# A change to a kernel

A Trainium2 kernel in raw Bass. Each change is traced through the code before it is run; then its result is given, and at the end why.

## The inputs

From the reference program:

~~~python
kernel_name = 'mk_adj_ffn_d2_adj_r2_b73b27'
~~~

The reference program's inputs, by name, type and shape:

~~~text
x: float32 [512, 128]
adj: int32 [512, 512]
L0_gnn_h_neigh: float32 [512, 128]
L0_gnn_Wq: float32 [128, 128]
L0_gnn_bq: float32 [128]
L0_gnn_Wk: float32 [128, 128]
L0_gnn_bk: float32 [128]
L0_gnn_Wv: float32 [128, 128]
L0_gnn_bv: float32 [128]
L0_gnn_Wo: float32 [128, 128]
L0_gnn_bo: float32 [128]
L0_gnn_E: float32 [2, 128]
L0_ffn_W1: float32 [128, 512]
L0_ffn_b1: float32 [512]
L0_ffn_Wg: float32 [512, 8]
L0_ffn_bg: float32 [8]
L0_ffn_Wd: float32 [8, 512, 128]
L0_ffn_bd: float32 [8, 128]
L1_gnn_Wq: float32 [128, 128]
L1_gnn_Wk: float32 [128, 128]
L1_ffn_Wg: float32 [128, 8]
L1_ffn_bg: float32 [8]
L1_ffn_W1: float32 [8, 128, 512]
L1_ffn_b1: float32 [8, 512]
L1_ffn_W2: float32 [8, 512, 128]
L1_ffn_b2: float32 [8, 128]
~~~

## The kernel

This version passes the check below. Parts that the changes do not touch are left out, as marked.

~~~python
from contextlib import ExitStack
import concourse.bass as bass
from concourse import mybir
F32 = mybir.dt.float32
F32R = mybir.dt.float32r
BF16 = mybir.dt.bfloat16
I32 = mybir.dt.int32
U32 = mybir.dt.uint32
ALU = mybir.AluOpType
ACT = mybir.ActivationFunctionType
AX = mybir.AxisListType.X
P = 128
N = 512
T = N // P
D = 128
H = 8
# ... lines 17 to 19 left out
HID = 512
KT = HID // P
E = 8
EH = E // 2
LN_EPS = 1e-5
COS_EPS = 1e-4
# ... lines 26 to 28 left out
BLOCK = 32
# ... lines 30 to 43 left out
N_ROWS = _place(ROWS, [("bv", 2 * P), ("bo", D), ("bg0", E), ("bg1", E), ("iota", E)])
N_CHUNKS = 2 * KT + 2 * E
# ... lines 46 to 52 stand in the diff
PROJ = {"k0": 2, "k1": 3, "q0": 5, "k": 6, "q": 7}
PROJ_NO = {name: i for i, name in enumerate(PROJ)}
V_BANKS = [2, 3]
MT_BANKS = [4, 5, 7, 3]
# ... lines 57 to 63 stand in the diff
        def sem(name):
            return ctx.enter_context(nc.semaphore(name))
        ps = ctx.enter_context(nc.psum_tensor("ps", [P, 8, 512], F32))
        x_sb = sb("x_sb", [P, T, D])
# ... lines 68 to 74 stand in the diff
        w_lo = sb("w_lo", [P, SLOTS, 512], F32R)
        mask = sb("mask", [P, T, N], BF16)
        maskT = sb("maskT", [P, T, N], BF16)
        identb = sb("identb", [P, P], BF16)
        sel = sb("sel", [P, E, P], F32R)
# ... lines 80 to 83 left out
        big = sb("big", [P, 16, 512])
        h_hi = sb("h_hi", [P, KT, 512], F32R)
        h_lo = sb("h_lo", [P, KT, 512], F32R)
        xbo = sb("xbo", [P, T, D])
        x1 = sb("x1", [P, T, D])
        x2 = sb("x2", [P, T, D])
        x3 = sb("x3", [P, T, D])
        xf = sb("xf", [P, T, D])
        f_sb = sb("f_sb", [P, T, D + 2])
        xn = sb("xn", [P, T, D])
        xT = sb("xT", [P, N])
        xT_hi = sb("xT_hi", [P, N], F32R)
        xT_lo = sb("xT_lo", [P, N], F32R)
        attn = sb("attn", [P, T, D])
# ... lines 98 to 103 stand in the diff
        base = sb("base", [P, N_POWERS])
        root = sb("root", [P, N_POWERS])
# ... lines 106 to 109 left out
        rec = sb("rec", [P, 2 * H])
        logit = sb("logit", [P, T, E])
        top = sb("top", [P, T, E])
        topi = sb("topi", [P, T, E], U32)
        topf = sb("topf", [P, T, E])
# ... lines 115 to 121 stand in the diff
        ss = sb("ss", [P, T, 2])
# ... lines 123 to 130 stand in the diff
        proj_hi = h_hi[:, 0:2, :]
# ... lines 132 to 138 stand in the diff
            a, b = EARLY[name]
            w = (b - a) // n
            return early_sb[:, a + i * w:a + (i + 1) * w]
        def l_(name, i=0, n=1):
            a, b = LATE[name]
            w = (b - a) // n
            return late_sb[:, a + i * w:a + (i + 1) * w]
        def early_cols(first, last):
            return slice(EARLY[first][0], EARLY[last][1])
        def r_(name):
            return rows_sb[:, ROWS[name][0]:ROWS[name][1]]
        def tok(t):
            return slice(t * P, (t + 1) * P)
        ident = e_("ident")
        names = """ld_x ld_base ld_all ld_keys ld_wv ld_late ld_rows ld_bias st_out
            mask_made msg_made identb_made sel_made ln1 ln2 ln4 fr
# ... lines 155 to 170 stand in the diff
            old = c - SLOTS
            if old < 0:
                return
            if old < WD_CHUNKS:
                eng.wait_ge(S["gm2"], 2 * T)
            elif (old - WD_CHUNKS) % 2 == 0:
                eng.wait_ge(S["h_mm"], KT * ((old - WD_CHUNKS) // 2 + 1))
            else:
                eng.wait_ge(S["y_mm"], (old - WD_CHUNKS) // 2 + 1)
        @block.sync
        def _(sp):
            sp.dma_start(x_sb[:, :, :], x.rearrange("(t p) d -> p t d", p=P)).then_inc(S["ld_x"], 16)
            c = early_cols("e1", "wk0")
            sp.dma_start(early_sb[:, c], early[:, c]).then_inc(S["ld_keys"], 16)
            c = early_cols("ident", "wq0")
            sp.dma_start(early_sb[:, c], early[:, c]).then_inc(S["ld_base"], 16)
            c = early_cols("wk", "fb1")
            sp.dma_start(early_sb[:, c], early[:, c]).then_inc(S["ld_all"], 16)
# ... lines 189 to 191 left out
            sp.dma_start(early_sb[:, c], early[:, c]).then_inc(S["ld_wv"], 16)
            for t in range(1, T):
                sp.dma_start(adj_sb[:, t, :], adj_t[t]).then_inc(ld_adj[t], 16)
            def stack(dst, src, p):
                sp.dma_start(dst.bitcast(F32), src.bitcast(F32)).then_inc(stacked[p], 16)
            for p in range(1, PAIRS):
                for part_, blocks in ((proj_hi, (0, 2)), (proj_lo, (1,))):
                    sp.wait_ge(S["pr_hi" if part_ is proj_hi else "pr_lo"], PROJ_NO["k"] + 1)
                    sp.wait_ge(S["zeroed_k"], 1)
# ... lines 201 to 206 left out
                sp.wait_ge(S["pr_hi"], PROJ_NO["q"] + 1)
                for b in range(2):
                    stack(q_st[b * BLOCK:(b + 1) * BLOCK, p, :], proj_hi[src, 1, :], p)
# ... lines 210 to 216 stand in the diff
                    sp.wait_ge(S["split"], c - STAGES + 1)
                sp.dma_start(stage[:, c % STAGES, :], chunks[c]).then_inc(ld_stage[c % STAGES], 16)
        @block.gpsimd
        def _(pool):
            nc.gpsimd.memset(minus_half[:, :], -0.5)
            nc.gpsimd.memset(one_row[:, :], 1.0)
            nc.gpsimd.memset(k_st[0:3 * BLOCK, 2:H, :].bitcast(F32), 0.0).then_inc(S["zeroed_k"], 1)
# ... lines 224 to 227 left out
            nc.gpsimd.memset(wT_st[:, :].bitcast(F32), 0.0).then_inc(S["zeroed"], 1)
            def power(name):
                a, b = POWER[name]
                pool.wait_ge(S["power_in"], POWER_NO[name] + 1)
                nc.gpsimd.tensor_tensor(root[:, a:b], base[:, a:b], minus_half[:, 0:b - a], ALU.pow)\
                    .then_inc(S["power_out"], 1)
            def split(c):
                pool.wait_ge(ld_stage[c % STAGES], 16 * (c // STAGES + 1))
                chunk_free(pool, c)
                raw, hi, lo = stage[:, c % STAGES, :], w_hi[:, c % SLOTS, :], w_lo[:, c % SLOTS, :]
# ... lines 238 to 247 stand in the diff
            def add_part(e):
# ... lines 249 to 254 stand in the diff
                if c == 0:
                    pool.wait_ge(S["ld_late"], 16)
                    wg = l_("wg0").rearrange("p (k e) -> p k e", k=KT)
                    nc.gpsimd.tensor_scalar(wg_st[:, :, 0:E], wg, 1.0, 0.0, ALU.mult, ALU.add)\
                        .then_inc(S["wg_hi"], 1)
# ... lines 260 to 283 stand in the diff
                split(c)
            for e in range(2, E - 1):
                add_part(e)
        @block.scalar
        def _(act):
            act.dma_start(rows_sb[:, :], rows.partition_broadcast(P)).then_inc(S["ld_rows"], 16)
            act.wait_ge(S["zeroed"], 1)
            nc.scalar.activation(warm[:, :], minus_half[:, 0:1], ACT.Exp).then_inc(S["warmed"], 1)
            def key_ones(heads):
                b = slice(3 * BLOCK, 4 * BLOCK)
                col = slice(3 * BLOCK + heads.start, 3 * BLOCK + heads.stop)
                nc.scalar.copy(k_st[b, heads, :], ident[b, col].unsqueeze(2)
                               .to_broadcast([BLOCK, heads.stop - heads.start, N])).then_inc(S["ones_made"], 1)
# ... lines 297 to 315 left out
            for h in range(H):
# ... lines 317 to 326 left out
                if h == 4:
                    nc.scalar.copy(o_sb[:, :], ps[:, 7, :]).then_inc(S["o_copied"], 1)
            act.wait_ge(S["warmed"], 1)
            nc.scalar.activation(warm[:, :], warm[:, :], ACT.Gelu).then_inc(S["warmed"], 1)
            act.wait_ge(S["pv1"], 4)
            act.wait_ge(S["o_tr"], 1)
            for i in range(2):
                nc.scalar.copy(o_sb[:, half_cols(i)], ps[:, 7, half_cols(i)]).then_inc(S["o_copied"], 1)
            for i in range(2):
                act.wait_ge(S["at_tr"], i + 1)
                nc.scalar.copy(xT[:, half_cols(i)], ps[:, 2 + i, 0:2 * P]).then_inc(S["at_copied"], 1)
            for i in range(2):
                act.wait_ge(S["xT2_tr"], i + 1)
                nc.scalar.copy(xT[:, half_cols(i)], ps[:, i, 0:2 * P]).then_inc(S["xT2"], 1)
            for c in range(KT):
                act.wait_ge(S["h0_mm"], c + 1)
                nc.scalar.activation(hf[:, c, :], ps[:, 3 + c, :], ACT.Gelu,
                                     bias=e_("hb1", c, KT)).then_inc(S["h0_act"], 1)
            act.wait_ge(S["lg0_mm"], 1)
# ... lines 346 to 376 stand in the diff
                    act.wait_ge(S["h_mm"], i + 1)
                    if i >= KT:
                        act.wait_ge(S["h_lo_s"], i - KT + 1)
                    nc.scalar.activation(hf[:, c, :], ps[:, (c + 1) % 4, :], ACT.Gelu,
                                         bias=e_("fb1", i, E * KT)).then_inc(S["h_act"], 1)
            def broadcast_copy(e):
# ... lines 383 to 388 stand in the diff
            hidden(2)
            broadcast_copy(0)
# ... lines 391 to 395 left out
            for t in range(T):
                act.wait_ge(S["out_made"], t + 1)
                act.dma_start(out[tok(t), :], x3[:, t, :]).then_inc(S["st_out"], 16)
            act.wait_ge(S["st_out"], 16 * T)
        @block.vector
        def _(dve):
            steps = {"n": 0, "stats": 0}
            def then(ins):
                steps["n"] += 1
                ins.then_inc(S["chain_v"], 1)
                dve.wait_ge(S["chain_v"], steps["n"])
            def power(name):
                dve.wait_ge(S["power_out"], POWER_NO[name] + 1)
                return root[:, POWER[name][0]:POWER[name][1]]
            def statistics(src, tiles):
                for t in tiles:
                    last = nc.vector.bn_stats(out=stats[:, t, :], in_=src[:, t, :])
                last.then_inc(S["stat_made"], len(tiles))
                steps["stats"] += len(tiles)
            def variances(tiles, name):
                dve.wait_ge(S["stat_made"], steps["stats"])
                for t in tiles:
                    last = nc.vector.bn_aggr(out=mv[:, t, :], in_=stats[:, t, :])
                then(last)
                a, b = POWER[name]
                nc.vector.tensor_scalar(base[:, a:b], mv[:, tiles[0]:tiles[-1] + 1, 1], LN_EPS, None, ALU.add)\
                    .then_inc(S["power_in"], 1)
            def scaled(src, dst, tiles, name, done):
                rstd = power(name)
# ... lines 425 to 431 stand in the diff
            dve.wait_ge(S["ld_x"], 16)
            statistics(x_sb, range(T))
            variances(range(T), "ln1")
            dve.wait_ge(S["ld_keys"], 16)
            nc.vector.tensor_scalar(msgT[:, :], e_("hnT"), e_("e1"), None, ALU.add).then_inc(S["msg_made"], 1)
# ... lines 437 to 447 left out
            def row_max(p, i):
# ... lines 449 to 451 left out
                nc.vector.tensor_tensor_reduce(out=ps[:, n % 2, :], in0=ps[:, n % 2, :], in1=mask[:, t, :],
                                               scale=1.0, scalar=-3e38, op0=ALU.add, op1=ALU.max,
# ... lines 454 to 503 left out
            nc.vector.tensor_tensor(xbo[:, :, :], x_sb[:, :, :], r_("bo").unsqueeze(1).to_broadcast([P, T, D]),
                                    ALU.add)
# ... lines 506 to 511 stand in the diff
            for half in range(2):
                normalise(1, half, half)
            for i in range(2):
                dve.wait_ge(S["op_mm"], i + 1)
                nc.vector.tensor_tensor(x1[:, 2 * i:2 * i + 2, :], ps[:, 4 + i, 0:2 * P].rearrange(
                    "p (t d) -> p t d", t=2), xbo[:, 2 * i:2 * i + 2, :], ALU.add).then_inc(S["x1_made"], 1)
# ... lines 518 to 522 left out
            nc.vector.tensor_copy(den[:, 0:1], rec[:, 0:1]).then_inc(S["lone_made"], 1)
            for c in range(KT):
                dve.wait_ge(S["h0_act"], c + 1)
                nc.vector.tensor_copy(h_hi[:, c, :], hf[:, c, :]).then_inc(S["h0_hi"], 1)
                dve.wait_ge(S["h0_hi"], c + 1)
                nc.vector.tensor_tensor(h_lo[:, c, :], hf[:, c, :], h_hi[:, c, :], ALU.subtract)\
                    .then_inc(S["h0_lo"], 1)
            def logits_top(x_, bias, x_lo=None):
                then(nc.vector.tensor_tensor(logit[:, :, :], x_, bias.unsqueeze(1).to_broadcast([P, T, E]), ALU.add))
                if x_lo is not None:
                    then(nc.vector.tensor_tensor(logit[:, :, :], logit[:, :, :], x_lo, ALU.add))
                for t in range(T):
                    last = nc.vector.max(out=top[:, t, :], in_=logit[:, t, :])
                then(last)
# ... lines 537 to 541 left out
            dve.wait_ge(S["lg0_tr"], 1)
            lg = ps[:, 6, 0:2 * T * E].rearrange("p (t e) -> p t e", t=T)
            logits_top(lg[:, :, 0:E], r_("bg0"), lg[:, :, E:2 * E])
            nc.vector.tensor_tensor(prob[:, :, :], logit[:, :, :], top[:, :, 0:1].to_broadcast([P, T, E]),
                                    ALU.subtract).then_inc(S["lg0_shift"], 1)
# ... lines 547 to 549 left out
            then(nc.vector.reciprocal(prec[:, :], psum_[:, :]))
            for t in range(T):
                last = nc.vector.tensor_scalar(gate[:, t, 0:E], r_("iota"), topf[:, t, 0:1], prec[:, t:t + 1],
# ... lines 553 to 596 stand in the diff
                    dve.wait_ge(S["h_act"], i + 1)
                    if e >= 1:
                        dve.wait_ge(S["y_mm"], e)
                    nc.vector.tensor_copy(h_hi[:, c, :], hf[:, c, :]).then_inc(S["h_hi_s"], 1)
                    dve.wait_ge(S["h_hi_s"], i + 1)
# ... lines 602 to 609 stand in the diff
                dve.wait_ge(S["lg1_tanh"], 1)
                nc.vector.tensor_scalar(w01[:, :, 0], psum_[:, :], -0.5, 0.5, ALU.mult, ALU.add)
                then(nc.vector.tensor_scalar(w01[:, :, 1], psum_[:, :], 0.5, 0.5, ALU.mult, ALU.add))
                for t in range(T):
                    last = nc.vector.tensor_scalar(oh[:, t, :], r_("iota"), topf[:, t, 1:2], w01[:, t, 1:2],
                                                   ALU.is_equal, ALU.mult)
                    nc.vector.tensor_scalar(prob[:, t, :], r_("iota"), topf[:, t, 0:1], w01[:, t, 0:1],
                                            ALU.is_equal, ALU.mult)
                then(nc.vector.tensor_copy(den[:, 0:1], rec[:, 0:1]))
                for b in (0, BLOCK):
# ... lines 620 to 629 stand in the diff
                if e >= 3:
                    dve.wait_ge(S["acc_made"], e - 1)
                dst = acc[:, :] if e == 0 else part[:, e % 2, :]
                ins = nc.vector.tensor_tensor(dst, ps[:, 4 + e % 2, :], wb[:, e, :], ALU.mult)
                ins.then_inc(S["part_made"], 1)
                if e == 0:
                    dve.wait_ge(S["part_made"], 1)
                    nc.vector.tensor_copy(den[:, 0:1], rec[:, 0:1]).then_inc(S["acc_made"], 1)
# ... lines 638 to 652 left out
        def _(pe):
            def mm(out_, lhsT, rhs, start=True, stop=True):
# ... lines 655 to 661 stand in the diff
                pe.wait_ge(S["ld_rows"], 16)
                pe.wait_ge(S["zeroed"], 1)
# ... lines 664 to 805 left out
            def three_terms(out_, a_hi, a_lo, b_hi, b_lo, start, stop):
                mm(out_, a_hi, b_hi, start=start, stop=False)
# ... lines 808 to 845 stand in the diff
                    mm(ps[0:2 * E, 7, :], wg_st[:, k, :], h_hi[:, k, :], k == 0, False)
                    last = mm(ps[0:2 * E, 7, :], wg_st[:, k, :], h_lo[:, k, :], False, k == KT - 1)
                last.then_inc(S["lg0_mm"], 1)
            def logits_back(_):
                pe.wait_ge(S["lg0_copied"], 1)
                for t in range(T):
# ... lines 852 to 895 stand in the diff
                return (WD_CHUNKS + 2 * e + 1) % SLOTS
# ... lines 897 to 909 stand in the diff
                    pe.wait_ge(S["part_made"], e - 1)
                s = w2_slot(e)
                for c in range(KT):
                    pe.wait_ge(S["h_lo_s"], e * KT + c + 1)
                    last = three_terms(ps[:, 4 + e % 2, :], w_hi[:, s, tok(c)], w_lo[:, s, tok(c)], h_hi[:, c, :],
                                       h_lo[:, c, :], c == 0, c == KT - 1)
                last.then_inc(S["y_mm"], 1)
            def broadcast_weights(e):
# ... lines 918 to 933 stand in the diff
            pe.wait_ge(S["sel_made"], 1)
            broadcast_weights(0)
            broadcast_weights(1)
            expert_out(1)
            for e in range(3, E + 1):
                if e < E:
                    hidden(e)
# ... lines 941 to 948 stand in the diff
            pe.wait_ge(S["part_made"], E)
            for t in range(T):
                last = mm(ps[:, 6, tok(t)], part[:, (E - 1) % 2, tok(t)], ident, False, t == T - 1)
            last.then_inc(S["fin_mm"], 1)
def _layout(inputs):
# ... lines 954 to 972 left out
    sel = np.zeros((P, E, P), f)
    for e in range(E):
        sel[e, e] = sel[BLOCK + e, e] = 1.0
    early = {
# ... lines 977 to 991 left out
    late = {
# ... lines 993 to 999 left out
    rows = {
# ... lines 1001 to 1006 left out
    return {
        "x": g["x"],
        "adj": g["adj"],
# ... lines 1010 to 1016 stand in the diff
    import numpy as np
# ... lines 1018 to 1029 left out
~~~

## The check

Each version is built for the chip and then run in the instruction-level simulator with its race detector on. The run must end, and the outputs must be finite and agree with the reference within bounds. A version can fail by a data race, a semaphore race, a deadlock, NaN or inf, wrong values, a read of memory that it has not written, or a refusal by the build. The simulator fills memory that was never written with NaN and refuses most reads of bytes that still belong to an earlier tile.

## Change 1, to the kernel above

~~~diff
--- before.py
+++ after.py
@@ -46,7 +46,8 @@
 WD_CHUNKS = 2 * KT
 SLOTS = 12
 STAGES = 4
-POWERS = [("ln1", T), ("ln2a", 2), ("ln2b", 2), ("f0", 1), ("f1", 1), ("f2", 1), ("f3", 1), ("ln4", T)]
+POWERS = [("ln1", T), ("ln2a", 2), ("ln2b", 2), ("f0", 1), ("f1", 1), ("f2", 1), ("f3", 1),
+          ("ln4a", 2), ("ln4b", 2)]
 POWER = {}
 N_POWERS = _place(POWER, POWERS)
 POWER_NO = {name: i for i, (name, _) in enumerate(POWERS)}
@@ -57,7 +58,8 @@
 A_LEAD = 3
 STACK_DMAS = 9
 WARM0 = 10
-def build(nc, x, adj, early, late, rows, biases, chunks, out):
+EARLY_SPLITS = 5
+def build(nc, x, adj, early, late, rows, bd, b2, chunks, out):
     with ExitStack() as ctx:
         def sb(name, shape, dt=F32):
             return ctx.enter_context(nc.sbuf_tensor(name, shape, dt))
@@ -68,7 +70,8 @@
         early_sb = sb("early_sb", [P, N_EARLY])
         late_sb = sb("late_sb", [P, N_LATE])
         rows_sb = sb("rows_sb", [P, N_ROWS])
-        bias_sb = sb("bias_sb", [E, 2 * D])
+        b2_sb = sb("b2_sb", [E, D])
+        bd_st = sb("bd_st", [P, E * D], F32R)
         stage = sb("stage", [P, STAGES, 512])
         adj_sb = stage[:, :, :].bitcast(I32)
         w_hi = sb("w_hi", [P, SLOTS, 512], F32R)
@@ -98,6 +101,8 @@
         o_sb = sb("o_sb", [P, N])
         acc = o_sb
         part = sb("part", [P, 2, N])
+        bd_sb = part[0:2 * BLOCK, :, :].rearrange("p a b -> p (a b)")
+        idle = sb("idle", [P, P], BF16)
         squares = sb("squares", [P, 2 * T, D], BF16)
         stats = sb("stats", [P, T, 6])
         mv = sb("mv", [P, T, 2])
@@ -115,7 +120,6 @@
         prob = sb("prob", [P, T, E])
         psum_ = sb("psum_", [P, T])
         gate = sb("gate", [P, T, 64])
-        gateT = sb("gateT", [E, N])
         wT_st = sb("wT_st", [P, N], F32R)
         w01 = sb("w01", [P, T, 2])
         oh = sb("oh", [P, T, E])
@@ -123,8 +127,10 @@
         rs = sb("rs", [P, T, 2])
         prec = sb("prec", [P, T])
         warm = sb("warm", [P, 1])
+        wg1_st = sb("wg1_st", [P, 2 * E], F32R)
         wg_st = sb("wg_st", [P, KT, 2 * E], F32R)
         lgT = sb("lgT", [2 * E, N])
+        gateT = lgT[0:E, :]
         one_row = sb("one_row", [1, P])
         lone = sb("lone", [P, T])
         diag = xbo
@@ -132,7 +138,7 @@
         proj_lo = h_lo[:, 0:2, :]
         hf = big[:, 0:KT, :]
         prob2 = big[:, 0:T, :]
-        kqn = big[:, 4:6, :].rearrange("p a (b c) -> p (a b) c", c=2 * D)
+        kqn = big[:, 4, :].rearrange("p (b c) -> p b c", c=D)
         kqT = big[:, 6:8, :]
         wb = big[:, 8:16, :]
         def e_(name, i=0, n=1):
@@ -155,16 +161,17 @@
             pr_mm pr_hi pr_lo v_mm v_made xT1_tr xT1 mt_tr mt_made
             sa rowmax negm_made nm_tr nm_in sb_mm exp1 pv1 o_copied o_tr o_normed
             at_tr at_copied op_mm x1_made xT2_tr xT2 h0_mm h0_act h0_hi h0_lo lg0_mm lg0_shift lg0_exp gate0
-            g0_tr g0_copied bd_mm gm2 combined xbd_made
-            lone_made diag_made f_tr f_copied kq_mm kq_ss kq_max kq_root kq_normed kq_tr kq_copied at2_mm exp2 pv2 x3_made
+            gm2 combined xc_made
+            lone_made diag_made f_tr f_copied kq_mm q_copied kq_ss kq_max kq_root kq_normed kq_tr kq_copied at2_mm exp2 pv2 x3_made
             xT4_tr xT4_hi xT4_lo xT4 h_mm h_act h_hi_s h_lo_s y_mm lg1_mm lg1_d lg1_tanh gate1
             w_tr w_st wb_mm wb_made part_made acc_made fin_mm out_made
-            power_in power_out split wd_free w1_free w2_free chain_v chain_g pool_chain zeroed zeroed_k zeroed_w ones_made wg_hi wg_made lg0_copied lg0_tr warmed stat_made""".split()
+            power_in power_out split wd_free w1_free w2_free chain_v chain_g pool_chain zeroed zeroed_k zeroed_w ones_made wg_hi wg_made wg1_hi wg1_made bd_hi bd_made ld_bd lg1_copied lg1_tr fs_made lg0_copied lg0_tr warmed stat_made""".split()
         S = {n: sem(n) for n in names}
         ld_adj = [sem(f"ld_adj{t}") for t in range(T)]
         stacked = [sem(f"stacked{p}") for p in range(PAIRS)]
         ld_stage = [sem(f"ld_stage{i}") for i in range(STAGES)]
         block = ctx.enter_context(nc.Block())
+        old, new = slice(0, (T - 1) * P), slice((T - 1) * P, N)
         def half_cols(i):
             return slice(2 * i * P, 2 * (i + 1) * P)
         def chunk_free(eng, c):
@@ -210,7 +217,8 @@
                 sp.wait_ge(S["pr_lo"], PROJ_NO["q"] + 1)
                 stack(q_st[2 * BLOCK:3 * BLOCK, p, :], proj_lo[src, 1, :], p)
             sp.dma_start(late_sb[:, :], late).then_inc(S["ld_late"], 16)
-            sp.dma_start(bias_sb[:, :], biases).then_inc(S["ld_bias"], 16)
+            sp.dma_start(bd_sb, bd.partition_broadcast(2 * BLOCK)).then_inc(S["ld_bd"], 16)
+            sp.dma_start(b2_sb[:, :], b2).then_inc(S["ld_bias"], 16)
             sp.wait_ge(S["mask_made"], T)
             for c in range(N_CHUNKS):
                 if c >= STAGES:
@@ -238,10 +246,7 @@
                 nc.gpsimd.tensor_scalar(hi, raw, 1.0, 0.0, ALU.mult, ALU.add).then_inc(S["pool_chain"], 1)
                 pool.wait_ge(S["pool_chain"], c + 1)
                 nc.gpsimd.tensor_tensor(lo, raw, hi, ALU.subtract).then_inc(S["split"], 1)
-            pool.wait_ge(S["zeroed"], 1)
             def norms(t):
-                pool.wait_ge(S["kq_ss"], t + 1)
-                nc.gpsimd.tensor_scalar(rs[:, t, :], ss[:, t, :], COS_EPS ** 2, None, ALU.max).then_inc(S["kq_max"], 1)
                 pool.wait_ge(S["kq_max"], t + 1)
                 nc.gpsimd.tensor_tensor(rs[:, t, :], rs[:, t, :], minus_half[:, 0:2], ALU.pow)\
                     .then_inc(S["kq_root"], 1)
@@ -249,6 +254,7 @@
                 pool.wait_ge(S["part_made"], e + 1)
                 pool.wait_ge(S["acc_made"], e)
                 nc.gpsimd.tensor_tensor(acc[:, :], acc[:, :], part[:, e % 2, :], ALU.add).then_inc(S["acc_made"], 1)
+            pool.wait_ge(S["zeroed"], 1)
             power("ln1")
             for c in range(SLOTS):
                 split(c)
@@ -260,24 +266,25 @@
                     pool.wait_ge(S["wg_hi"], 1)
                     nc.gpsimd.tensor_tensor(wg_st[:, :, E:2 * E], wg, wg_st[:, :, 0:E], ALU.subtract)\
                         .then_inc(S["wg_made"], 1)
+                    nc.gpsimd.tensor_scalar(wg1_st[:, 0:E], l_("wg1"), 1.0, 0.0, ALU.mult, ALU.add)\
+                        .then_inc(S["wg1_hi"], 1)
+                    pool.wait_ge(S["wg1_hi"], 1)
+                    nc.gpsimd.tensor_tensor(wg1_st[:, E:2 * E], l_("wg1"), wg1_st[:, 0:E], ALU.subtract)\
+                        .then_inc(S["wg1_made"], 1)
             power("ln2a")
             power("ln2b")
             pool.wait_ge(S["lone_made"], 1)
             for t in range(T):
                 last = nc.gpsimd.tensor_tensor(diag[:, t, :], ident, lone[:, t:t + 1].to_broadcast([P, P]), ALU.mult)
             last.then_inc(S["diag_made"], 1)
-            power("f0")
-            power("f1")
-            norms(0)
-            power("f2")
-            norms(1)
-            power("f3")
-            norms(2)
-            norms(3)
-            for c in range(SLOTS, SLOTS + 4):
+            for t in range(T):
+                power(f"f{t}")
+                norms(t)
+            for c in range(SLOTS, SLOTS + EARLY_SPLITS):
                 split(c)
-            power("ln4")
-            for c in range(SLOTS + 4, N_CHUNKS - 2):
+            power("ln4a")
+            power("ln4b")
+            for c in range(SLOTS + EARLY_SPLITS, N_CHUNKS - 2):
                 split(c)
             add_part(1)
             for c in range(N_CHUNKS - 2, N_CHUNKS):
@@ -346,31 +353,45 @@
             nc.scalar.copy(lgT[:, :], ps[0:2 * E, 7, :]).then_inc(S["lg0_copied"], 1)
             act.wait_ge(S["lg0_shift"], 1)
             nc.scalar.activation(prob[:, :, :], prob[:, :, :], ACT.Exp).then_inc(S["lg0_exp"], 1)
-            for t in range(T):
+            def features_copy(t):
                 act.wait_ge(S["f_tr"], t + 1)
-                nc.scalar.copy(xT[:, tok(t)], ps[:, 4, 0:P]).then_inc(S["f_copied"], 1)
+                nc.scalar.copy(xT[:, tok(t)], ps[:, 7, 0:P]).then_inc(S["f_copied"], 1)
+            def lengths(t):
                 act.wait_ge(S["kq_mm"], t + 1)
                 for i in range(2):
                     last = nc.scalar.activation(squares[:, 2 * t + i, :], ps[:, 5, i * D:(i + 1) * D], ACT.Square,
                                                 accum_out=ss[:, t, i:i + 1])
                 last.then_inc(S["kq_ss"], 1)
+                nc.scalar.copy(kqT[:, 1, tok(t)], ps[:, 5, 2 * D:3 * D]).then_inc(S["q_copied"], 1)
+            def keys_normed(t):
                 act.wait_ge(S["kq_root"], t + 1)
-                for i in range(2):
-                    last = nc.scalar.activation(kqn[:, t, i * D:(i + 1) * D], ps[:, 5, i * D:(i + 1) * D], ACT.Copy,
-                                                scale=rs[:, t, i:i + 1])
-                last.then_inc(S["kq_normed"], 1)
+                nc.scalar.activation(kqn[:, t, :], ps[:, 5, 0:D], ACT.Copy, scale=rs[:, t, 0:1])\
+                    .then_inc(S["kq_normed"], 1)
                 act.wait_ge(S["kq_tr"], t + 1)
-                nc.scalar.copy(kqT[:, :, tok(t)], ps[:, 6, 0:2 * P].rearrange("p (a b) -> p a b", a=2))\
-                    .then_inc(S["kq_copied"], 1)
-            for j in range(T):
-                act.wait_ge(S["at2_mm"], j + 1)
-                nc.scalar.activation(prob2[:, j, :], ps[:, j, :], ACT.Exp).then_inc(S["exp2"], 1)
+                nc.scalar.copy(kqT[:, 0, tok(t)], ps[:, 6, 0:P]).then_inc(S["kq_copied"], 1)
+            def attend(i, j, bank, cols):
+                act.wait_ge(S["at2_mm"], i + 1)
+                nc.scalar.activation(prob2[:, j, cols], ps[:, bank, cols], ACT.Exp, scale=rs[:, j, 1:2])\
+                    .then_inc(S["exp2"], 1)
+            for t in range(T - 1):
+                features_copy(t)
+                lengths(t)
+                keys_normed(t)
+            t = T - 1
+            attend(0, 0, 2, old)
+            features_copy(t)
+            attend(1, 1, 3, old)
+            lengths(t)
+            attend(2, 2, 4, old)
+            keys_normed(t)
+            attend(3, t, 7, slice(0, N))
+            for j in range(t):
+                attend(4 + j, j, 2 + j, new)
             act.wait_ge(S["warmed"], 2)
             nc.scalar.activation(warm[:, :], warm[:, :], ACT.Gelu).then_inc(S["warmed"], 1)
-            act.wait_ge(S["xT4_tr"], 1)
-            nc.scalar.copy(xT_hi[:, :], ps[:, 0, :]).then_inc(S["xT4_hi"], 1)
-            act.wait_ge(S["xT4_lo"], 1)
-            nc.scalar.copy(xT[:, :], ps[:, 0, :]).then_inc(S["xT4"], 1)
+            for i in range(2):
+                act.wait_ge(S["xT4_tr"], i + 1)
+                nc.scalar.copy(xT_hi[:, half_cols(i)], ps[:, 4 + i, 0:2 * P]).then_inc(S["xT4_hi"], 1)
             def hidden(e):
                 for c in range(KT):
                     i = e * KT + c
@@ -383,6 +404,8 @@
                 act.wait_ge(S["wb_mm"], e + 1)
                 nc.scalar.copy(wb[:, e, :], ps[:, 6 + e % 2, :]).then_inc(S["wb_made"], 1)
             hidden(0)
+            act.wait_ge(S["lg1_mm"], 1)
+            nc.scalar.copy(lgT[:, :], ps[0:2 * E, 6, :]).then_inc(S["lg1_copied"], 1)
             act.wait_ge(S["lg1_d"], 1)
             nc.scalar.activation(psum_[:, :], psum_[:, :], ACT.Tanh, scale=0.5).then_inc(S["lg1_tanh"], 1)
             hidden(1)
@@ -425,7 +448,8 @@
                 for i, t in enumerate(tiles):
                     nc.vector.tensor_scalar(dst[:, t, 0:D], src[:, t, :], mv[:, t, 0:1], rstd[:, i:i + 1],
                                             ALU.subtract, ALU.mult).then_inc(done, 1)
-            nc.vector.memset(squares[:, 0, :], 0.0).then_inc(S["zeroed_w"], 1)
+            nc.vector.memset(idle[:, :], 0.0).then_inc(S["zeroed_w"], 1)
+            nc.vector.memset(bd_st[2 * BLOCK:P, :].bitcast(F32), 0.0).then_inc(S["zeroed_w"], 1)
             def normalise_rows(src, dst, tiles, name, done):
                 variances(tiles, name)
                 scaled(src, dst, tiles, name, done)
@@ -506,6 +530,11 @@
             dve.wait_ge(S["ld_late"], 16)
             nc.vector.tensor_copy(sel[:, :, :], l_("sel").rearrange("p (e m) -> p e m", e=E))\
                 .then_inc(S["sel_made"], 1)
+            both, low = slice(0, 2 * BLOCK), slice(BLOCK, 2 * BLOCK)
+            dve.wait_ge(S["ld_bd"], 16)
+            then(nc.vector.tensor_copy(bd_st[both, :], bd_sb))
+            nc.vector.tensor_tensor(bd_st[low, :], bd_sb[low, :], bd_st[low, :], ALU.subtract)\
+                .then_inc(S["bd_made"], 1)
             nc.vector.tensor_scalar(lone[:, :], mx[:, :, 0], LEAST_MAX, None, ALU.is_lt)
             for half in range(2):
                 normalise(0, half, 7)
@@ -553,44 +582,59 @@
                                                ALU.is_equal, ALU.mult)
             last.then_inc(S["gate0"], 1)
             dve.wait_ge(S["gate0"], 1)
-            dve.wait_ge(S["g0_tr"], 1)
-            nc.vector.tensor_copy(gateT[:, :], ps[0:E, 6, :]).then_inc(S["g0_copied"], 1)
-            dve.wait_ge(S["bd_mm"], 1)
-            nc.vector.tensor_tensor(x1[:, :, :], x1[:, :, :], ps[:, 7, :].rearrange("p (t d) -> p t d", t=T),
-                                    ALU.add).then_inc(S["xbd_made"], 1)
-            dve.wait_ge(S["xbd_made"], 1)
-            def combine(t):
-                for half in range(2):
-                    dve.wait_ge(S["gm2"], 2 * t + half + 1)
-                    for e in range(half * EH, (half + 1) * EH):
-                        ins = nc.vector.scalar_tensor_tensor(
-                            out=x2[:, t, :], in0=ps[:, 2 * (t % 2) + half, (e % EH) * D:(e % EH + 1) * D],
-                            scalar=gate[:, t, e:e + 1], in1=(x1 if e == 0 else x2)[:, t, :],
-                            op0=ALU.mult, op1=ALU.add)
-                        if e < E - 1:
-                            then(ins)
-                ins.then_inc(S["combined"], 1)
-                dve.wait_ge(S["combined"], t + 1)
+            def combine(t, half):
+                dve.wait_ge(S["gm2"], 2 * t + half + 1)
+                for e in range(half * EH, (half + 1) * EH):
+                    ins = nc.vector.scalar_tensor_tensor(
+                        out=x2[:, t, :], in0=ps[:, 2 * ((t + 1) % 2) + half, (e % EH) * D:(e % EH + 1) * D],
+                        scalar=gate[:, t, e:e + 1], in1=(x1 if e == 0 else x2)[:, t, :],
+                        op0=ALU.mult, op1=ALU.add)
+                    if e < E - 1:
+                        then(ins)
+                if half:
+                    ins.then_inc(S["combined"], 1)
+                    dve.wait_ge(S["combined"], t + 1)
+            def bound(t):
+                dve.wait_ge(S["kq_ss"], t + 1)
+                a = POWER[f"f{t}"][0]
+                nc.vector.scalar_tensor_tensor(out=rs[:, t, :], in0=base[:, a:a + 1].to_broadcast([P, 2]),
+                                               scalar=COS_EPS ** 2, in1=ss[:, t, :], op0=ALU.mult, op1=ALU.max)\
+                    .then_inc(S["kq_max"], 1)
             for t in range(T):
-                combine(t)
+                combine(t, 0)
+                if t:
+                    scaled(x2, f_sb, [t - 1], f"f{t - 1}", S["fr"])
+                    bound(t - 1)
+                combine(t, 1)
                 statistics(x2, [t])
-                normalise_rows(x2, f_sb, [t], f"f{t}", S["fr"])
+                variances([t], f"f{t}")
+                nc.vector.tensor_scalar(xn[:, t, :], x2[:, t, :], mv[:, t, 0:1], None, ALU.subtract)\
+                    .then_inc(S["xc_made"], 1)
+            scaled(x2, f_sb, [T - 1], f"f{T - 1}", S["fr"])
+            bound(T - 1)
             dve.wait_ge(S["fr"], T)
-            then(nc.vector.scalar_tensor_tensor(out=xf[:, :, :], in0=f_sb[:, :, 0:D], scalar=0.5, in1=x2[:, :, :],
-                                                op0=ALU.mult, op1=ALU.add))
-            dve.wait_ge(S["pv2"], T)
-            then(nc.vector.reciprocal(rec[:, 0:T], ps[:, 4:8, D]))
-            for t in range(T + 1):
-                if t < T:
-                    nc.vector.scalar_tensor_tensor(out=x3[:, t, :], in0=ps[:, 4 + t, 0:D], scalar=rec[:, t:t + 1],
+            nc.vector.scalar_tensor_tensor(out=xf[:, :, :], in0=f_sb[:, :, 0:D], scalar=0.5, in1=x2[:, :, :],
+                                           op0=ALU.mult, op1=ALU.add).then_inc(S["fs_made"], 1)
+            dve.wait_ge(S["fs_made"], 1)
+            for i in range(2):
+                dve.wait_ge(S["pv2"], i + 1)
+                a = ps[:, i, 0:2 * (D + 2)].rearrange("p (t d) -> p t d", t=2)
+                tiles = [2 * i, 2 * i + 1]
+                then(nc.vector.reciprocal(rec[:, 2 * i:2 * i + 2], a[:, :, D]))
+                for k, t in enumerate(tiles):
+                    nc.vector.scalar_tensor_tensor(out=x3[:, t, :], in0=a[:, k, 0:D], scalar=rec[:, t:t + 1],
                                                    in1=xf[:, t, :], op0=ALU.mult, op1=ALU.add)\
                         .then_inc(S["x3_made"], 1)
-                if t >= 1:
-                    dve.wait_ge(S["x3_made"], t)
-                    statistics(x3, [t - 1])
-            normalise_rows(x3, xn, range(T), "ln4", S["ln4"])
-            dve.wait_ge(S["xT4_hi"], 1)
-            nc.vector.tensor_tensor(xT_lo[:, :], ps[:, 0, :], xT_hi[:, :], ALU.subtract).then_inc(S["xT4_lo"], 1)
+                for t in tiles:
+                    dve.wait_ge(S["x3_made"], t + 1)
+                    statistics(x3, [t])
+                variances(tiles, "ln4a" if i == 0 else "ln4b")
+            scaled(x3, xn, [0, 1], "ln4a", S["ln4"])
+            scaled(x3, xn, [2, 3], "ln4b", S["ln4"])
+            for i in range(2):
+                dve.wait_ge(S["xT4_hi"], i + 1)
+                nc.vector.tensor_tensor(xT_lo[:, half_cols(i)], ps[:, 4 + i, 0:2 * P], xT_hi[:, half_cols(i)],
+                                        ALU.subtract).then_inc(S["xT4_lo"], 1)
             def split_hidden(e):
                 for c in range(KT):
                     i = e * KT + c
@@ -602,8 +646,9 @@
                     nc.vector.tensor_tensor(h_lo[:, c, :], hf[:, c, :], h_hi[:, c, :], ALU.subtract)\
                         .then_inc(S["h_lo_s"], 1)
             def routing():
-                dve.wait_ge(S["lg1_mm"], 1)
-                logits_top(ps[:, 6, 0:T * E].rearrange("p (t e) -> p t e", t=T), r_("bg1"))
+                dve.wait_ge(S["lg1_tr"], 1)
+                lg = ps[:, 7, 0:2 * T * E].rearrange("p (t e) -> p t e", t=T)
+                logits_top(lg[:, :, 0:E], r_("bg1"), lg[:, :, E:2 * E])
                 nc.vector.tensor_tensor(psum_[:, :], top[:, :, 1], top[:, :, 0], ALU.subtract)\
                     .then_inc(S["lg1_d"], 1)
                 top_numbers()
@@ -620,10 +665,10 @@
                     last = nc.vector.tensor_tensor(gate[:, :, b:b + E], prob[:, :, :], oh[:, :, :], ALU.add)
                 last.then_inc(S["gate1"], 1)
                 dve.wait_ge(S["w_tr"], 1)
-                then(nc.vector.tensor_copy(wT_st[0:64, :], ps[0:64, 7, :]))
-                nc.vector.tensor_copy(gateT[:, :], ps[0:E, 7, :])
+                then(nc.vector.tensor_copy(wT_st[0:64, :], ps[0:64, 6, :]))
+                nc.vector.tensor_copy(gateT[:, :], ps[0:E, 6, :])
                 b = slice(BLOCK, 2 * BLOCK)
-                nc.vector.tensor_tensor(wT_st[b, :], ps[b, 7, :], wT_st[b, :], ALU.subtract).then_inc(S["w_st"], 1)
+                nc.vector.tensor_tensor(wT_st[b, :], ps[b, 6, :], wT_st[b, :], ALU.subtract).then_inc(S["w_st"], 1)
             def weigh(e):
                 dve.wait_ge(S["y_mm"], e + 1)
                 dve.wait_ge(S["wb_made"], e + 1)
@@ -655,7 +700,7 @@
                 return nc.tensor.matmul(out_, lhsT, rhs, start=start, stop=stop, skip_group_check=True)
             def keep_warm(count, bank):
                 for _ in range(count):
-                    mm(ps[:, bank, :], squares[:, 0, :], squares[:, 0, :].unsqueeze(1).to_broadcast([P, 4, P]))
+                    mm(ps[:, bank, :], idle[:, :], idle[:, :].unsqueeze(1).to_broadcast([P, 4, P]))
             def project(name, w, src):
                 mm(ps[:, PROJ[name], :], w, src).then_inc(S["pr_mm"], 1)
             def values(i):
@@ -808,38 +853,61 @@
                 mm(out_, a_hi, b_lo, start=False, stop=False)
                 return mm(out_, a_lo, b_hi, start=False, stop=stop)
             def experts_tile(t, after):
+                bank = 2 * ((t + 1) % 2)
                 if t >= 2:
                     pe.wait_ge(S["combined"], t - 1)
                 for half in range(2):
+                    mm(ps[:, bank + half, :], sel[:, 0, :], bd_st[:, half * EH * D:(half + 1) * EH * D], True, False)
                     for k in range(KT):
                         c = 2 * k + half
-                        if t == 0:
-                            pe.wait_ge(S["h0_lo"], k + 1)
-                            pe.wait_ge(S["split"], c + 1)
-                        last = three_terms(ps[:, 2 * (t % 2) + half, :], h_hi[:, k, tok(t)], h_lo[:, k, tok(t)],
-                                           w_hi[:, c, :], w_lo[:, c, :], k == 0, k == KT - 1)
+                        last = three_terms(ps[:, bank + half, :], h_hi[:, k, tok(t)], h_lo[:, k, tok(t)],
+                                           w_hi[:, c, :], w_lo[:, c, :], False, k == KT - 1)
                         if k == KT - 1:
                             last.then_inc(S["gm2"], 1)
                         for at, step, tile in after:
                             if at == half * KT + k:
                                 step(tile)
+            def first_tile():
+                pe.wait_ge(S["split"], WD_CHUNKS)
+                pe.wait_ge(S["sel_made"], 1)
+                pe.wait_ge(S["bd_made"], 1)
+                for half in range(2):
+                    if half:
+                        pe.wait_ge(S["h0_act"], 1)
+                    mm(ps[:, 2 + half, :], sel[:, 0, :], bd_st[:, half * EH * D:(half + 1) * EH * D], True, False)
+                def low(k):
+                    pe.wait_ge(S["h0_lo"], k + 1)
+                    for half in range(2):
+                        last = mm(ps[:, 2 + half, :], h_lo[:, k, tok(0)], w_hi[:, 2 * k + half, :], False, k == KT - 1)
+                        if k == KT - 1:
+                            last.then_inc(S["gm2"], 1)
+                for k in range(KT):
+                    pe.wait_ge(S["h0_hi"], k + 1)
+                    for half in range(2):
+                        for w in (w_hi, w_lo):
+                            mm(ps[:, 2 + half, :], h_hi[:, k, tok(0)], w[:, 2 * k + half, :], False, False)
+                    if k:
+                        low(k - 1)
+                low(KT - 1)
             def features_back(t):
-                pe.wait_ge(S["fr"], t + 1)
-                if t:
+                pe.wait_ge(S["xc_made"], t + 1)
+                if t == 0:
+                    pe.wait_ge(S["lg0_copied"], 1)
+                else:
                     pe.wait_ge(S["f_copied"], t)
-                nc.tensor.transpose(ps[:, 4, 0:P], f_sb[:, t, 0:D], ident).then_inc(S["f_tr"], 1)
+                nc.tensor.transpose(ps[:, 7, 0:P], xn[:, t, :], ident).then_inc(S["f_tr"], 1)
             def keys_queries(t):
                 pe.wait_ge(S["f_copied"], t + 1)
                 if t:
                     pe.wait_ge(S["kq_normed"], t)
-                mm(ps[:, 5, 0:2 * D], xT[:, tok(t)], l_("wkq")).then_inc(S["kq_mm"], 1)
-            def keys_queries_back(t):
+                    pe.wait_ge(S["q_copied"], t)
+                mm(ps[:, 5, 0:2 * D], xT[:, tok(t)], l_("wkq"))
+                mm(ps[:, 5, 2 * D:3 * D], l_("wkq")[:, D:2 * D], xT[:, tok(t)]).then_inc(S["kq_mm"], 1)
+            def keys_back(t):
                 pe.wait_ge(S["kq_normed"], t + 1)
                 if t:
                     pe.wait_ge(S["kq_copied"], t)
-                for i in range(2):
-                    last = nc.tensor.transpose(ps[:, 6, i * P:(i + 1) * P], kqn[:, t, i * D:(i + 1) * D], ident)
-                last.then_inc(S["kq_tr"], 1)
+                nc.tensor.transpose(ps[:, 6, 0:P], kqn[:, t, :], ident).then_inc(S["kq_tr"], 1)
             def logits(_):
                 pe.wait_ge(S["wg_made"], 1)
                 for k in range(KT):
@@ -852,44 +920,63 @@
                     last = nc.tensor.transpose(ps[:, 6, t * 2 * E:(t + 1) * 2 * E], lgT[:, tok(t)],
                                                ident[0:2 * E, 0:2 * E])
                 last.then_inc(S["lg0_tr"], 1)
-            def gates_back(_):
-                pe.wait_ge(S["gate0"], 1)
-                for t in range(T):
-                    last = nc.tensor.transpose(ps[0:E, 6, tok(t)], gate[:, t, 0:E], ident)
-                last.then_inc(S["g0_tr"], 1)
-            def gated_bias(_):
-                pe.wait_ge(S["g0_copied"], 1)
-                pe.wait_ge(S["ld_bias"], 16)
-                for t in range(T):
-                    last = mm(ps[:, 7, tok(t)], gateT[:, tok(t)], bias_sb[:, 0:D])
-                last.then_inc(S["bd_mm"], 1)
-            experts_tile(0, [(3, logits, 0), (5, logits_back, 0)])
-            experts_tile(1, [(1, gates_back, 0), (2, gated_bias, 0)])
-            experts_tile(2, [(0, features_back, 0), (2, keys_queries, 0), (6, keys_queries_back, 0)])
-            experts_tile(3, [(0, features_back, 1), (2, keys_queries, 1), (6, keys_queries_back, 1)])
-            for t in range(2, T):
-                features_back(t)
-                keys_queries(t)
-                keys_queries_back(t)
+            def attention(j, bank, cols):
+                mm(ps[:, bank, cols], identb[:, :], maskT[:, j, cols], stop=False)
+                mm(ps[:, bank, cols], kqT[:, 1, tok(j)], kqT[:, 0, cols], start=False).then_inc(S["at2_mm"], 1)
+            def pv_out(t):
+                return ps[:, t // 2, (t % 2) * (D + 2):(t % 2 + 1) * (D + 2)]
+            def own_features(t):
+                mm(pv_out(t), diag[:, t, :], f_sb[:, t, :], t % 2 == 0, False)
+            def propagate(t, j):
+                return mm(pv_out(t), prob2[:, j, tok(t)], f_sb[:, j, :], False, t % 2 == 1 and j == T - 1)
+            first_tile()
+            logits(0)
+            experts_tile(1, [(1, logits_back, 0)])
+            experts_tile(2, [(5, features_back, 0), (6, keys_queries, 0)])
+            experts_tile(3, [(0, keys_back, 0), (1, features_back, 1), (2, keys_queries, 1), (4, keys_back, 1),
+                             (5, features_back, 2), (6, keys_queries, 2)])
+            last_tile = T - 1
+            keys_back(2)
+            pe.wait_ge(S["kq_copied"], last_tile)
+            attention(0, 2, old)
+            features_back(last_tile)
+            attention(1, 3, old)
+            attention(2, 4, old)
+            keys_queries(last_tile)
             pe.wait_ge(S["combined"], T)
+            pe.wait_ge(S["diag_made"], 1)
+            pe.wait_ge(S["fr"], last_tile)
+            for t in (0, 1):
+                own_features(t)
+            for j in range(last_tile):
+                pe.wait_ge(S["exp2"], j + 1)
+                for t in (0, 1):
+                    propagate(t, j)
+                if j == 0:
+                    own_features(2)
+                    pe.wait_ge(S["fr"], T)
+                    own_features(3)
+                propagate(2, j)
+            keys_back(last_tile)
             pe.wait_ge(S["kq_copied"], T)
-            for j in range(T):
-                mm(ps[:, j, :], identb[:, :], maskT[:, j, :], stop=False)
-                mm(ps[:, j, :], kqT[:, 1, tok(j)], kqT[:, 0, :], start=False).then_inc(S["at2_mm"], 1)
-            pe.wait_ge(S["diag_made"], 1)
-            pe.wait_ge(S["xbd_made"], 1)
-            for t in range(T):
-                mm(ps[:, 4 + t, 0:D + 2], diag[:, t, :], f_sb[:, t, :], True, False)
-            for j in range(T):
-                pe.wait_ge(S["exp2"], j + 1)
-                for t in range(T):
-                    last = mm(ps[:, 4 + t, 0:D + 2], prob2[:, j, tok(t)], f_sb[:, j, :], False, j == T - 1)
-                    if j == T - 1:
-                        last.then_inc(S["pv2"], 1)
-            for t in range(T):
-                pe.wait_ge(S["ln4"], t + 1)
-                last = nc.tensor.transpose(ps[:, 0, tok(t)], xn[:, t, :], ident)
-            last.then_inc(S["xT4_tr"], 1)
+            attention(last_tile, 7, slice(0, N))
+            for j in range(last_tile):
+                attention(j, 2 + j, new)
+            pe.wait_ge(S["exp2"], T)
+            for t in range(last_tile):
+                last = propagate(t, last_tile)
+                if t == 1:
+                    last.then_inc(S["pv2"], 1)
+            last = propagate(last_tile, last_tile)
+            for j in range(last_tile):
+                pe.wait_ge(S["exp2"], T + j + 1)
+                last = mm(pv_out(last_tile), prob2[:, j, new], f_sb[:, j, :], False, j == last_tile - 1)
+            last.then_inc(S["pv2"], 1)
+            for i in range(2):
+                for t in (2 * i, 2 * i + 1):
+                    pe.wait_ge(S["ln4"], t + 1)
+                    last = nc.tensor.transpose(ps[:, 4 + i, (t % 2) * P:(t % 2 + 1) * P], xn[:, t, :], ident)
+                last.then_inc(S["xT4_tr"], 1)
             def w1_slot(e):
                 return (WD_CHUNKS + 2 * e) % SLOTS
             def w2_slot(e):
@@ -897,13 +984,17 @@
             def hidden(e):
                 pe.wait_ge(S["split"], WD_CHUNKS + 2 * e + 1)
                 s = w1_slot(e)
-                for c in range(KT):
-                    if e:
-                        pe.wait_ge(S["h_act"], (e - 1) * KT + c + 1)
-                    elif c == KT - 1:
-                        pe.wait_ge(S["xT4"], 1)
-                    three_terms(ps[:, (c + 1) % 4, :], w_hi[:, s, tok(c)], w_lo[:, s, tok(c)], xT_hi[:, :],
-                                xT_lo[:, :], True, True).then_inc(S["h_mm"], 1)
+                for i in range(2 if e == 0 else 1):
+                    cols = half_cols(i) if e == 0 else slice(0, N)
+                    for c in range(KT):
+                        if e:
+                            pe.wait_ge(S["h_act"], (e - 1) * KT + c + 1)
+                        elif c == 0:
+                            pe.wait_ge(S["xT4_lo"], i + 1)
+                        last = three_terms(ps[:, (c + 1) % 4, cols], w_hi[:, s, tok(c)], w_lo[:, s, tok(c)],
+                                           xT_hi[:, cols], xT_lo[:, cols], True, True)
+                        if e or i:
+                            last.then_inc(S["h_mm"], 1)
             def expert_out(e):
                 pe.wait_ge(S["split"], WD_CHUNKS + 2 * e + 2)
                 if e >= 2:
@@ -918,16 +1009,19 @@
                 if e >= 2:
                     pe.wait_ge(S["wb_made"], e - 1)
                 mm(ps[:, 6 + e % 2, :], sel[:, e, :], wT_st[:, :]).then_inc(S["wb_mm"], 1)
-            pe.wait_ge(S["xT4_lo"], 1)
             hidden(0)
+            pe.wait_ge(S["wg1_made"], 1)
+            mm(ps[0:2 * E, 6, :], wg1_st[:, :], xT_hi[:, :], True, False)
+            mm(ps[0:2 * E, 6, :], wg1_st[:, :], xT_lo[:, :], False, True).then_inc(S["lg1_mm"], 1)
+            hidden(1)
+            pe.wait_ge(S["lg1_copied"], 1)
             for t in range(T):
-                last = mm(ps[:, 6, t * E:(t + 1) * E], xT[:, tok(t)], l_("wg1"))
-            last.then_inc(S["lg1_mm"], 1)
-            hidden(1)
+                last = nc.tensor.transpose(ps[:, 7, t * 2 * E:(t + 1) * 2 * E], lgT[:, tok(t)], ident[0:2 * E, 0:2 * E])
+            last.then_inc(S["lg1_tr"], 1)
             expert_out(0)
             pe.wait_ge(S["gate1"], 1)
             for t in range(T):
-                last = nc.tensor.transpose(ps[0:64, 7, tok(t)], gate[:, t, :], ident)
+                last = nc.tensor.transpose(ps[0:64, 6, tok(t)], gate[:, t, :], ident)
             last.then_inc(S["w_tr"], 1)
             hidden(2)
             pe.wait_ge(S["w_st"], 1)
@@ -941,8 +1035,9 @@
                 broadcast_weights(e - 1)
                 expert_out(e - 1)
             pe.wait_ge(S["wb_made"], E)
+            pe.wait_ge(S["ld_bias"], 16)
             for t in range(T):
-                mm(ps[:, 6, tok(t)], gateT[:, tok(t)], bias_sb[:, D:2 * D], t == 0, False)
+                mm(ps[:, 6, tok(t)], gateT[:, tok(t)], b2_sb[:, :], t == 0, False)
             pe.wait_ge(S["acc_made"], E - 1)
             for t in range(T):
                 mm(ps[:, 6, tok(t)], acc[:, tok(t)], ident, False, False)
@@ -1010,7 +1105,8 @@
         "early": np.concatenate([early[k] for k in EARLY], axis=1),
         "late": np.concatenate([late[k] for k in LATE], axis=1),
         "rows": np.concatenate([rows[k] for k in ROWS]),
-        "biases": np.concatenate([g["L0_ffn_bd"], g["L1_ffn_b2"]], axis=1),
+        "bd": g["L0_ffn_bd"].reshape(-1),
+        "b2": g["L1_ffn_b2"],
         "chunks": np.concatenate([wd, w12], axis=0),
     }
 def kernel(**inputs):
~~~

### Trace

1. Hunks in order.
- `POWERS`: `ln4` becomes `ln4a`, `ln4b`, two columns each.
- `build` takes `bd`, `b2`. `EARLY_SPLITS = 5`.
- Buffers: `b2_sb`, `bd_st`, `wg1_st`, `idle` are new; `bd_sb` is a view of `part`; `gateT` a view of `lgT`; `kqn` is `big[:, 4]`.
- Semaphores: new ones for bias, centred features, queries, and logits of layer 1; `zeroed_w` gets two increments.
- SP: DMA of `bd` and `b2`.
- Pool: `wg1_st` split, norms per tile, the max moves to DVE.
- ACT: `lengths`, `keys_normed`, `attend`; halves of `xT_hi`; `lgT` copy.
- DVE: `bd_st`, half combines, `bound`, pv in two banks, ln4 in halves, new routing source.
- PE: `first_tile`, banks swapped, attention split into `old`/`new`, two-half `hidden(0)`, F32R logits.

2. Bias. `bd_sb` is 2*512 = 1024 columns = E*D on partitions 0..63. DVE waits `ld_bd` 16, copies, waits through `then`, subtracts on partitions 32..63, then `bd_made`. Rows 64..127 are set to zero earlier on the same queue. `sel[:, 0, :]` is one in rows 0 and 32, so the matmul gives hi + lo of every expert's bias for every token. Gate times (product + bias) equals the old gated bias. `part` is next written by DVE in `weigh`, long after those reads. Whether lines left out use `part` earlier cannot be seen.

3. `zeroed_w` goes to 1 with `idle` and 2 with `bd_st`. The PE wait is in left-out lines. Both increments come from one strict FIFO engine, and a wait of 1 is met by the `idle` memset, which `keep_warm` needs. `bd_st` is covered by `bd_made`.

4. `first_tile`: does it write bank 3 while ACT reads it? h0 sits in banks 3..6. Half 0 writes bank 2; half 1 first does `pe.wait_ge(S["h0_act"], 1)`, which is the read of bank 3. k=0: hi terms in banks 2, 3. k=1: hi, then `low(0)`. k=3: hi, `low(2)`, `low(3)`; `gm2` becomes 1 with bank 2 and 2 with bank 3, and nothing follows in either. `start` is only on the bias matmul, over all 512 columns.

5. Bank swap. Tile t uses 2*((t+1)%2): 2, 0, 2, 0; `combine` uses the same formula. Tile 2 waits `combined` 1, tile 3 waits 2. `gm2` for tile 3 is 7, 8, and `chunk_free` wants 8.

6. Deadlock through the new interleave?
- PE tile 2, step 5: `xc_made` 1, after combine(0,1) with `gm2` 2. Step 6: `f_copied` 1. Then `kq_ss` 1, DVE `bound(0)`, Pool `norms(0)`, `kq_normed` 1. DVE got to `bound(0)` after `gm2` 3, issued in tile 1.
- Tile 3: `keys_back(0)`; `features_back(1)` needs `xc_made` 2, from combine(1,1) at `gm2` 4. `keys_back(1)` needs `bound(1)`, reached after `gm2` 5, already issued in tile 2. `features_back(2)` needs combine(2,1), `gm2` 6.
- `bound(2)` follows combine(3,0), `gm2` 7, which tile 3 gave at half 0.
- Last: PE needs `fr` 4 before `keys_back(3)`. DVE runs `scaled` for f3 before `bound(3)`; Pool reaches `power("f3")` after `norms(2)`. ACT does `attend(0)` to `attend(2)` before waiting for `kq_tr` 4, so `exp2` 3 arrives. No cycle.

7. `attention(0, 2, old)` writes bank 2, read by combine(2), and PE waited only `combined` 2. `features_back(2)` waited `xc_made` 3, which DVE raises after `combined` 3. Bank 3 closes the same way. Banks 0 and 1 are first written after `combined` T.

8. Banks 6 and 7. `features_back(0)` waits `lg0_copied` for bank 7. `keys_back(0)` overwrites the bank 6 logits that DVE reads; it waits `kq_normed` 1, which descends from `bound(0)`, later on DVE than that read. `attention(3, 7)` comes after `f_copied` 4.

9. Bank 5 takes keys and queries in columns 0..255 and the transposed query in 256..383, each with `start`. The second clears bits, not data, by the PSUM page of the Trainium skill, and nothing accumulates on the first part afterwards. The next tile waits `kq_normed` and `q_copied`.

10. Arithmetic. Centred features scale k and q by sqrt(var+eps). `bound` takes max(COS_EPS²·(var+eps), ss) from `base`, the same bound multiplied through. `base` is finished because `scaled` waited `power_out` just before. The query scale `rs[:, j, 1:2]` is on the partition that is the query token of block j, so it matches. The mask is now multiplied by 1/|q| also; its value is in left-out lines. A very negative value survives this; a modest one would leak weight for large |q|. That stays open.

11. Attention counts. `at2_mm`: 1..3 old, 4 full, 5..7 new. ACT waits 1, 2, 3, 4, then 5+j. `exp2` follows to 7. The new-column writes in banks 2..4 come after `exp2` 3, so `start` clearing hits finished data. kqT old columns need `kq_copied` 3, waited.

12. pv packing. Tiles 0, 1 in bank 0 and 2, 3 in bank 1, 130 columns each. `start` only for even t; own_features(1) and (3) find clear bits and overwrite. No later `start` reaches either bank before DVE reads. `propagate(3, 3)` carries `stop` early; `last_mm` has no effect, and the group check is skipped. Tile 3 gets j=3, then 0, 1, 2; complete. `pv2` 1 is bank 0, 2 is bank 1.

13. ln4. Banks 4, 5 are free after `exp2` 7. `power_in` order is ln1, ln2a, ln2b, f0..f3, ln4a, ln4b, matching `POWER_NO` 7 and 8. `xn` is rewritten after `pv2`, past all its transposes. Pool splits chunks 12..16 before `ln4a`; old is 0..4, so only `gm2` 8 is needed.

14. `hidden(0)`: half 0 waits `xT4_lo` 1, half 1 waits 2. Each three-term group is complete before `start` in the other half. `h_mm` rises only at i=1, to 4.

15. Routing 1. `wg1_made` is waited; bank 6 is free by `kq_copied` 4. lgT is copied, transposed to bank 7, and summed hi + lo with one PSUM input per instruction. `gateT` overwrites lgT after `lg1_tr`. `w_tr` uses bank 6 after `lg1_copied`; the bank 6 broadcast waits `w_st`. DVE must split hidden 0 before routing, in left-out lines.

16. Space: +4096 +256 +64 −512 −2048 = +1856 bytes per partition; the total cannot be formed from the printed lines.

17. No fault was found in the printed lines. The riskiest new access is the early attention into banks 2 and 3, closed by `pe.wait_ge(S["xc_made"], t + 1)` at t = 2. The residual risks are the mask value under the query scale and unseen uses of `part`. The forecast is a pass.

Verdict before the run: it passes the check (chance of passing: 83 in 100).

### Result

The version passed the check.

## Why change 1 passed

A near version failed with a semaphore race:

~~~text
SemaphoreRace: The program ends on core 0 but no engine of the core is ordered after these semaphore increments. Wait for each on core 0 before the program ends (a plain Pool drain also waits for Pool's own DMAs):
  semaphore $107 ld_bias: SP (I-108) (incremented it to 16)
~~~

From that version to this one:

~~~diff
--- before.py
+++ after.py
@@ -1036,4 +1036,5 @@
                 expert_out(e - 1)
             pe.wait_ge(S["wb_made"], E)
+            pe.wait_ge(S["ld_bias"], 16)
             for t in range(T):
                 mm(ps[:, 6, tok(t)], gateT[:, tok(t)], b2_sb[:, :], t == 0, False)
~~~

The change removes `gated_bias`, whose `pe.wait_ge(S["ld_bias"], 16)` had also covered the later reads of `bias_sb`. The layer 0 bias now arrives under `ld_bd`. The other half becomes `b2_sb`, still loaded by SP with `.then_inc(S["ld_bias"], 16)` and read only by `mm(ps[:, 6, tok(t)], gateT[:, tok(t)], b2_sb[:, :], t == 0, False)`. The easiest break was to lose the wait together with the removed block. The new `pe.wait_ge(S["ld_bias"], 16)` directly before that loop keeps it right.

The near version differs by that line alone. Its message says that no engine is ordered after `ld_bias`, which SP (I-108) raised to 16, when the program ends. That rule comes from the message. With the line, PE waits for the full 16, so the increment is observed and the load has landed before the four matmuls read it.

By the DMA page of the Trainium skill, the full increment is what shows that the data has landed, and no queue order replaces it. Without the line the matmuls would also read `b2_sb` with no printed wait on its load. The load is issued long before, so stale data looks unlikely. The message does not name that read, and its effect on a chip is not run.

The trace in hindsight. The forecast was right, but the trace never traced the deciding line. Step 1 notes the "DMA of `bd` and `b2`"; step 2 follows only `bd`, and step 15 stops before the final bias matmuls. No step lists the wait lost with `gated_bias` or finds it again before the `b2_sb` loop.

Step 7 is false as worded: "Banks 0 and 1 are first written after `combined` T". By the formula in step 5, expert tiles 1 and 3 write those banks earlier; it is the `own_features` and `propagate` writes that follow `combined` T.

Steps 3, 10, 15 and the remark on `part` in step 2 leaned on left-out lines. The result settles for the checked inputs the mask doubt, in the simulator the unseen uses of `part`, and also the unformed space total.

To carry over. When a removed block held the only wait on a load's semaphore and part of that load is still read elsewhere, check that a wait for the full 16 now stands before the remaining reader, so that the increment is also observed before the program ends.
